# A change to a kernel

A Trainium2 kernel in raw Bass. Each change is traced through the code before it is run; then its result is given, and at the end why.

## The inputs

From the reference program:

~~~python
kernel_name = 'mk_gnn_resnorm_d4_gnn_r32_33bad8'
~~~

The reference program's inputs, by name, type and shape:

~~~text
x: float32 [3125, 256]
src: int32 [53125]
dst: int32 [53125]
edge_attr_16: float32 [53125, 16]
edge_attr_4: float32 [53125, 4]
edge_attr_64: float32 [53125, 64]
L0_gnn_W_message: float32 [320, 256]
L0_gnn_mlp_W0: float32 [256, 256]
L0_gnn_mlp_b0: float32 [256]
L0_gnn_mlp_W1: float32 [256, 256]
L0_gnn_mlp_b1: float32 [256]
L0_gnn_mlp_W2: float32 [256, 256]
L0_gnn_mlp_b2: float32 [256]
L0_gnn_ln_aggr_scale: float32 [256]
L0_gnn_ln_aggr_bias: float32 [256]
L0_gnn_ln_out_scale: float32 [256]
L0_gnn_ln_out_bias: float32 [256]
L1_gnn_W1l: float32 [256, 512]
L1_gnn_W1r: float32 [256, 512]
L1_gnn_a1: float32 [4, 128]
L1_gnn_b1: float32 [512]
L1_gnn_W2l: float32 [512, 256]
L1_gnn_W2r: float32 [512, 256]
L1_gnn_a2: float32 [1, 256]
L1_gnn_b2: float32 [256]
L2_gnn_Wq: float32 [256, 256]
L2_gnn_bq: float32 [256]
L2_gnn_Wk: float32 [256, 256]
L2_gnn_bk: float32 [256]
L2_gnn_Wv: float32 [256, 256]
L2_gnn_bv: float32 [256]
L2_gnn_Wo: float32 [256, 256]
L2_gnn_bo: float32 [256]
L3_gnn_W_up0: float32 [64, 64]
L3_gnn_W_up1: float32 [64, 64]
L3_gnn_M1: float32 [16, 64]
L3_gnn_M2: float32 [64, 64]
L3_gnn_M3: float32 [64, 64]
L3_gnn_M4: float32 [64, 256]
L3_gnn_W_lin0: float32 [64, 64]
L3_gnn_W_lin1: float32 [64, 64]
L3_gnn_Wsc0: float32 [64, 64]
L3_gnn_Wsc1: float32 [64, 64]
L3_gnn_Wc0: float32 [64, 5]
L3_gnn_Wc1: float32 [64, 4]
L3_gnn_WB0: float32 [64, 64]
L3_gnn_WB1: float32 [64, 64]
L3_gnn_gamma0: float32 [64]
L3_gnn_beta0: float32 [64]
L3_gnn_gamma1: float32 [64]
~~~

## The kernel

This version passes the check below. Parts that the changes do not touch are left out, as marked.

~~~python
from contextlib import ExitStack
import numpy as np
import concourse.bass as bass
from concourse import mybir
ALU = mybir.AluOpType
ACT = mybir.ActivationFunctionType
AX = mybir.AxisListType
F32 = mybir.dt.float32
I32 = mybir.dt.int32
P = 128
N_NODES = 3125
N_EDGES = 53125
D = 256
D_EA64, D_EA16 = 64, 16
WN = -(-N_NODES // P)
CW = 5
CHUNKS = WN // CW
NP = WN * P
WX = WN + 1
J = 4
NB = 4
GE = P * J
# ... lines 23 to 30 left out
SLOPE = 0.2
# ... lines 32 to 38 left out
        self.groups, self.edges = groups, groups * GE
        self.key, self.other = key, other
        self.key_around = dram(name + "_key_f", (self.edges + 2,))
        self.key_f = self.key_around[1:self.edges + 1]
# ... lines 43 to 50 left out
class Stages:
    def __init__(self, sem, names):
        self.sem, self.names = sem, list(names)
        self.n = len(self.names)
        self.start = NB * self.n
    def at(self, name, step):
        return (step + NB) * self.n + self.names.index(name) + 1
class Chain:
    def __init__(self, sem, names):
        self.sem, self.names = sem, list(names)
    def at(self, name):
        return self.names.index(name) + 1
def settle(eng):
    eng.nop(nofuse=True)
def column(v):
    return v.rearrange("(p a) -> p a", a=1)
def row_everywhere(v):
    return v.rearrange("(a n) -> a n", a=1).broadcast_to([P, v.shape[-1]])
# ... lines 69 to 71 left out
        sb = lambda n, s, d=F32: ctx.enter_context(nc.sbuf_tensor(tag + n, s, d))
        sem = lambda n: ctx.enter_context(nc.semaphore(tag + n))
# ... lines 74 to 97 left out
        loaded, stored, listed = sem("st_loaded"), sem("st_stored"), sem("st_listed")
        pool_done, dve_done, pe_done = sem("st_pool"), sem("st_dve"), sem("st_pe")
        block = ctx.enter_context(nc.Block())
# ... lines 101 to 114 left out
        def _(pool):
            nc.gpsimd.iota(m.iota[:, :], [[1, P]], base=0, channel_multiplier=0,
                           allow_small_or_imprecise_dtypes=True).then_inc(pool_done, 1)
            nc.gpsimd.iota(m.node[:, :], [[P, WX]], base=0, channel_multiplier=1,
                           allow_small_or_imprecise_dtypes=True).then_inc(pool_done, 1)
            nc.gpsimd.iota(m.base[:, :], [[P, WX]], base=0, channel_multiplier=0,
                           allow_small_or_imprecise_dtypes=True).then_inc(pool_done, 1)
            nc.gpsimd.iota(k_i[:, :], [[1, KC]], base=0, channel_multiplier=KC).then_inc(pool_done, 1)
        @block.tensor
        def _(pe):
            pe.wait_ge(dve_done, 12)
            nc.tensor.matmul(ps[:, 0:NG + 1], count_b[:, :], below[:, :], start=True, stop=True)
            nc.tensor.matmul(ps[:, 256:256 + NG], wmin_b[:, :], m.ident[0:NG, 0:NG],
                             start=True, stop=True).then_inc(pe_done, 1)
# ... lines 129 to 131 left out
            def link(ins):
                n[0] += 1
                ins.then_inc(dve_done, 1)
                dve.wait_ge(dve_done, n[0])
# ... lines 136 to 169 left out
def drive(eng, o, front, back=None):
# ... lines 171 to 179 left out
def window_of(eng, o, k):
    return eng.value_load(o.wk[0:1, bass.ds(k, 1)], min_val=0, max_val=WX - 1)
def group_of(eng, o, k):
    return eng.value_load(o.gk[0:1, bass.ds(k, 1)], min_val=0, max_val=o.groups - 1)
def over_groups(eng, n, front=None, middle=None, back=None):
# ... lines 185 to 196 left out
def edge_sums(nc, m, o, tag, table, W, total, attr=None, prob=None, H=1):
    with ExitStack() as ctx:
        sb = lambda n, s, d=F32: [ctx.enter_context(nc.sbuf_tensor(f"{tag}_{n}{b}", s, d)) for b in range(NB)]
        sem = lambda n: ctx.enter_context(nc.semaphore(f"{tag}_{n}"))
        A = attr.shape[-1] if attr is not None else 0
        idx, key_c = sb("idx", [P, J], I32), sb("key_c", [P, J])
        attrs = sb("attr", [P, J, A]) if A else None
        probs = sb("prob", [P, J, H]) if prob is not None else None
        rel, hot, rows = sb("rel", [P, J]), sb("hot", [P, J, P]), sb("rows", [P, J, table.shape[-1]])
        sums = [ctx.enter_context(nc.psum_tensor(f"{tag}_sums{b}", [P, 512], F32)) for b in range(2)] * 2
        loaded = [sem(f"loaded{b}") for b in range(NB)]
        gathered = [m.dma_sem(f"{tag}_gathered{b}") for b in range(NB)]
        hots = Stages(sem("hots"), ["rel", "hot"])
        weighed = Stages(sem("weighed"), [f"tile{j}" for j in range(J)])
        pe_s = Stages(sem("pe"), ["sum"])
        merges = Stages(sem("merges"), ["merged"])
        zeroed = sem("zeroed")
        loads = 2 + (attr is not None) + (prob is not None)
        block = ctx.enter_context(nc.Block())
# ... lines 216 to 221 left out
                    sp.wait_ge(pe_s.sem, pe_s.at("sum", k - NB))
# ... lines 223 to 232 left out
        def _(pool):
            nc.gpsimd.memset(total[:, :, :], 0.0).then_inc(zeroed, 1)
            def front(k, i, b):
                pool.wait_ge(loaded[b], 16 * loads * (i + 1))
                pool.wait_ge(pe_s.sem, pe_s.at("sum", k - NB))
                settle(pool)
                for j in range(J):
                    pool.indirect_dma_start(
                        out=rows[b][:, j, :], out_offset=None, in_=table,
                        in_offset=bass.IndirectOffsetOnAxis(ap=idx[b][:, j:j + 1], axis=0)).then_inc(gathered[b], 16)
            drive(pool, o, front)
# ... lines 244 to 247 left out
                pe.wait_ge(hots.sem, hots.at("hot", k))
# ... lines 249 to 270 left out
                dve.wait_ge(hots.sem, hots.at("rel", k))
                dve.wait_ge(pe_s.sem, pe_s.at("sum", k - NB))
# ... lines 273 to 284 left out
            def back(k, i, b):
                w = window_of(dve, o, k)
                dve.wait_ge(pe_s.sem, pe_s.at("sum", k))
                dve.wait_ge(merges.sem, merges.at("merged", k - 1))
                a = total[:, bass.ds(w, 1), :].rearrange("p a c -> p (a c)")
                nc.vector.tensor_tensor(a, a, sums[b][:, 0:W + A], ALU.add).then_inc(merges.sem, 1)
            drive(dve, o, front, back)
def sort_edges(nc, m, o, tag):
    NG, EP = o.groups, o.edges
    with ExitStack() as ctx:
        one = lambda n, s, d=F32: ctx.enter_context(nc.sbuf_tensor(f"{tag}_{n}", s, d))
        two = lambda n, s, d=F32: [one(f"{n}{b}", s, d) for b in range(2)]
        bank = lambda n: ctx.enter_context(nc.psum_tensor(f"{tag}_{n}", [P, 512], F32))
        sem = lambda n: ctx.enter_context(nc.semaphore(f"{tag}_{n}"))
        run = two("run", [P, J, WX])
        lower = one("lower", [P, P])
        C = EP // P
        CB = max(n for n in range(1, 24) if C % (2 * n) == 0)
        with ExitStack() as first:
# ... lines 304 to 318 left out
            def _(sp):
                sp.dma_start(pair_all[:, :, :], o.unsorted.rearrange("(p c) t -> p c t", p=P)).then_inc(loaded, 16)
                sp.wait_ge(dve_done, 8)
                sp.dma_start(o.cols.rearrange("(p c) t -> p c t", p=P), cols[:, :, :]).then_inc(stored, 16)
                sp.dma_start(o.key_in_f.rearrange("(p c) -> p c", p=P), flat[0][:, :]).then_inc(stored, 16)
                sp.dma_start(o.key_in_lo.rearrange("(p c) -> p c", p=P), flat[1][:, :]).then_inc(stored, 16)
                sp.wait_ge(stored, 48)
            @block.gpsimd
            def _(pool):
                nc.gpsimd.memset(zero[:, :], 0.0).then_inc(loaded, 1)
                nc.gpsimd.memset(ones[:, :], 1.0).then_inc(loaded, 1)
# ... lines 330 to 343 left out
            def _(dve):
                n = [0]
                def link(ins):
                    n[0] += 1
                    ins.then_inc(dve_done, 1)
                    dve.wait_ge(dve_done, n[0])
# ... lines 350 to 359 left out
                with dve.Fori(0, C // CB // 2) as i:
                    for b in range(2):
                        dve.wait_ge(counted, 2 * i + b + 1)
                        part = bass.ds((2 * i + b) * CB, CB)
# ... lines 364 to 375 left out
        with ExitStack() as second:
            tmp = lambda n, s, d=F32: second.enter_context(nc.sbuf_tensor(f"{tag}_{n}", s, d))
            two = lambda n, s, d=F32: [tmp(f"{n}{b}", s, d) for b in range(2)]
            pair, col = two("pair", [P, J, 2], I32), two("col", [P, J, 3])
            row_r, lo_r = two("row_r", [P, GE]), two("lo_r", [P, GE])
            hot, hot_t, high = two("hot", [P, J, P]), two("hot_t", [P, J, P]), two("high", [P, J, WX])
            tied = tmp("tied", [P, J, P])
            tie, place = two("tie", [P, J]), tmp("place", [P, J])
            at_sel = tmp("at_sel", [P, J, WX])
            place_i = two("place_i", [P, J], I32)
            hist, at = [second.enter_context(nc.psum_tensor(f"{tag}_hist{b}", [P, 512], F32)) for b in range(2)], \
                [second.enter_context(nc.psum_tensor(f"{tag}_at{b}", [P, 512], F32)) for b in range(2)]
            loaded = [sem(f"b_loaded{b}") for b in range(2)]
# ... lines 389 to 395 stand in the diff
            @block.sync
            def _(sp):
# ... lines 398 to 404 stand in the diff
                    sp.wait_ge(pool_s.sem, pool_s.at("scattered", k - 2))
                    sp.dma_start(pair[b][:, :, :], o.unsorted[part, :].rearrange("(p j) t -> p j t", j=J)).then_inc(pair_loaded[b], 16)
                over_groups(sp, NG, front)
            @block.gpsimd
            def _(pool):
                pool.sem_inc(pool_s.sem, pool_s.start)
                def front(k, i, b):
                    pool.wait_ge(pair_loaded[b], 16 * (i + 1))
                    pool.wait_ge(back_s.sem, back_s.at("placed", k))
# ... lines 414 to 418 left out
                def back(k, i, b):
                    pool.wait_ge(scattered[b], 16 * J * (i + 1))
                    pool.sem_inc(pool_s.sem, 1)
                over_groups(pool, NG, front, back=back)
            @block.tensor
            def _(pe):
                pe.sem_inc(hist_s.sem, hist_s.start)
                pe.sem_inc(at_s.sem, at_s.start)
                def front(k, i, b):
                    pe.wait_ge(front_s.sem, front_s.at("hots", k))
                    pe.wait_ge(back_s.sem, back_s.at(f"run{J}", k - 2))
                    for j in range(J):
                        mm = nc.tensor.matmul(hist[b][:, j * WX:(j + 1) * WX], hot[b][:, j, :], high[b][:, j, :], start=True, stop=True)
                    mm.then_inc(hist_s.sem, 1)
                def back(k, i, b):
                    pe.wait_ge(back_s.sem, back_s.at("picked", k - 2))
                    pe.wait_ge(back_s.sem, back_s.at(f"run{J}", k))
                    for j in range(J):
                        mm = nc.tensor.matmul(at[b][:, j * WX:(j + 1) * WX], hot_t[b][:, j, :], run[b][:, j, :], start=True, stop=True)
                    mm.then_inc(at_s.sem, 1)
                over_groups(pe, NG, front=front, middle=back)
            @block.vector
            def _(dve):
                dve.sem_inc(front_s.sem, front_s.start)
                dve.sem_inc(back_s.sem, back_s.start)
                def front(k, i, b):
                    dve.wait_ge(loaded[b], 48 * (i + 1))
# ... lines 446 to 453 stand in the diff
                        ins = nc.vector.scalar_tensor_tensor(tied[:, j, :], row_r[b][:, :].rearrange("p (e j) -> p j e", j=J)[:, j, :],
                                                             col[b][:, j, 0:1], lower[:, :], ALU.is_equal, ALU.mult, accum_out=tie[b][:, j:j + 1])
                    ins.then_inc(front_s.sem, 1)
                def middle(k, i, b):
                    dve.wait_ge(hist_s.sem, hist_s.at("hist", k))
                    dve.wait_ge(back_s.sem, back_s.at(f"run{J}", k - 1))
                    for j in range(J):
                        to = run[b][:, j + 1, :] if j < J - 1 else run[1 - b][:, 0, :]
                        if j == J - 1:
                            dve.wait_ge(at_s.sem, at_s.at("at", k - 1))
                        nc.vector.tensor_tensor(to, run[b][:, j, :], hist[b][:, j * WX:(j + 1) * WX], ALU.add).then_inc(back_s.sem, 1)
                        dve.wait_ge(back_s.sem, back_s.at(f"run{j + 1}", k))
                def back(k, i, b):
                    def link(name, ins):
                        ins.then_inc(back_s.sem, 1)
                        dve.wait_ge(back_s.sem, back_s.at(name, k))
                    dve.wait_ge(front_s.sem, front_s.at("tie", k))
# ... lines 471 to 479 stand in the diff
            pair_all, row, col = tmp("pairs", [P, C, 2], I32), tmp("row", [P, C], I32), tmp("col_s", [P, C], I32)
            loaded, split, stored = sem("c_loaded"), sem("c_split"), sem("c_stored")
            ends = tmp("ends", [1, 2])
            block = third.enter_context(nc.Block())
            @block.sync
            def _(sp):
                sp.dma_start(pair_all[:, :, :], o.sorted.rearrange("(p c) t -> p c t", p=P)).then_inc(loaded, 16)
                sp.wait_ge(split, 3)
                sp.dma_start(o.key.rearrange("(p c) -> p c", p=P), row[:, :]).then_inc(stored, 16)
                sp.dma_start(o.other.rearrange("(p c) -> p c", p=P), col[:, :]).then_inc(stored, 16)
                sp.dma_start(o.key_around[0:1].rearrange("(a c) -> a c", a=1), ends[:, 0:1]).then_inc(stored, 16)
                sp.dma_start(o.key_around[EP + 1:EP + 2].rearrange("(a c) -> a c", a=1), ends[:, 1:2]).then_inc(stored, 16)
                sp.wait_ge(stored, 64)
            @block.vector
            def _(dve):
                nc.vector.memset(ends[:, :], -1.0).then_inc(split, 1)
                dve.wait_ge(loaded, 16)
                nc.vector.tensor_copy(row[:, :], pair_all[:, :, 0:1].rearrange("p c a -> p (c a)")).then_inc(split, 1)
                nc.vector.tensor_copy(col[:, :], pair_all[:, :, 1:2].rearrange("p c a -> p (c a)")).then_inc(split, 1)
def edge_scores(nc, m, o, tag, H, C, source, target, scores, att=None):
    W, JH = H * C, J * H
    TW = W + H if att is not None else W
    with ExitStack() as ctx:
        two = lambda n, s, d=F32: [ctx.enter_context(nc.sbuf_tensor(f"{tag}_{n}{b}", s, d)) for b in range(2)]
        sem = lambda n: ctx.enter_context(nc.semaphore(f"{tag}_{n}"))
        idx = two("idx", [P, J, 2], I32)
        near, far = two("near", [P, J, TW]), two("far", [P, J, TW])
        part = two("part", [P, JH])
        loaded = [sem(f"loaded{b}") for b in range(2)]
        gathered = [m.dma_sem(f"{tag}_gathered{b}") for b in range(2)]
        sums = Stages(sem("sums"), [f"sum{j}" for j in range(J)])
        relus = Stages(sem("relus"), [f"relu{j}" for j in range(J)])
        done = Stages(sem("done"), ["part", "score"])
        block = ctx.enter_context(nc.Block())
        @block.sync
        def _(sp):
            pairs = o.sorted.rearrange("(p c) t -> p c t", p=P)
            def front(k, i, b):
                sp.wait_ge(sums.sem, sums.at("sum0", k - 2))
                sp.dma_start(idx[b][:, :, :], pairs[:, bass.ds(k * J, J), :]).then_inc(loaded[b], 16)
            over_groups(sp, o.groups, front)
        @block.gpsimd
        def _(pool):
            def front(k, i, b):
                pool.wait_ge(loaded[b], 16 * (i + 1))
                pool.wait_ge(done.sem, done.at("score", k - 2))
                settle(pool)
                for j in range(J):
                    for t, (to, table) in enumerate(((near, target), (far, source))):
                        pool.indirect_dma_start(
                            out=to[b][:, j, :], out_offset=None, in_=table,
                            in_offset=bass.IndirectOffsetOnAxis(ap=idx[b][:, j, t:t + 1], axis=0)).then_inc(gathered[b], 16)
            over_groups(pool, o.groups, front)
        @block.scalar
        def _(act):
            def back(k, i, b):
                for j in range(J):
                    act.wait_ge(sums.sem, sums.at(f"sum{j}", k))
                    nc.scalar.activation(near[b][:, j, 0:W], near[b][:, j, 0:W], ACT.Relu).then_inc(relus.sem, 1)
            if att is not None:
                act.sem_inc(relus.sem, relus.start)
                over_groups(act, o.groups, back=back)
        @block.vector
        def _(dve):
            for s in (sums, done):
                dve.sem_inc(s.sem, s.start)
            def back(k, i, b):
# ... lines 547 to 550 left out
                if att is None:
                    dve.wait_ge(sums.sem, sums.at(f"sum{J - 1}", k))
                    nc.vector.tensor_reduce(part[b][:, :], near[b][:, :, :].rearrange("p j (h c) -> p (j h) c", h=H), AX.X, ALU.add).then_inc(done.sem, 1)
                    dve.wait_ge(done.sem, done.at("part", k))
                    settle(dve)
                    nc.vector.tensor_copy(scores[:, bass.ds(k * J, J), :].rearrange("p j h -> p (j h)"), part[b][:, :]).then_inc(done.sem, 1)
                else:
                    for j in range(J):
                        dve.wait_ge(relus.sem, relus.at(f"relu{j}", k))
                        settle(dve)
                        for h in range(H):
                            span = near[b][:, j, h * C:(h + 1) * C]
                            r = j * H + h
                            ins = nc.vector.tensor_tensor_reduce(span, span, att[:, h * C:(h + 1) * C], 1.0 - SLOPE, 0.0,
                                                                 ALU.mult, ALU.add, part[b][:, r:r + 1])
                    ins.then_inc(done.sem, 1)
                    dve.wait_ge(done.sem, done.at("part", k))
# ... lines 568 to 574 stand in the diff
        sem = lambda n: ctx.enter_context(nc.semaphore(f"{tag}_{n}"))
        key, before, after = one("key", [P, C]), one("before", [P, C]), one("after", [P, C])
        first, last = one("first", [P, C]), one("last", [P, C])
        fence = one("fence", [P, C])
# ... lines 579 to 585 left out
        loaded, stored = sem("loaded"), sem("stored")
# ... lines 587 to 592 left out
        pe_s = Chain(sem("pe"), ["any"] + [f"{s}_{n}" for s in passes for n in ("row", "column")])
        act_s = Chain(sem("act"), ["exp"])
        block = ctx.enter_context(nc.Block())
        @block.sync
# ... lines 597 to 602 stand in the diff
        @block.tensor
        def _(pe):
            pe.wait_ge(dve_s.sem, dve_s.at("any_last"))
            nc.tensor.matmul(turned[0:H, 0:P], any_first[:, :].broadcast_to([P, H]), m.ident[:, :], start=True, stop=True)
            nc.tensor.matmul(turned[0:H, P:2 * P], any_last[:, :].broadcast_to([P, H]), m.ident[:, :], start=True, stop=True).then_inc(pe_s.sem, 1)
# ... lines 608 to 613 left out
        def _(act):
            act.wait_ge(dve_s.sem, dve_s.at("arg"))
            nc.scalar.activation(scores[:, :, :], scores[:, :, :], ACT.Exp).then_inc(act_s.sem, 1)
        @block.vector
        def _(dve):
            def link(name, ins):
                ins.then_inc(dve_s.sem, 1)
                dve.wait_ge(dve_s.sem, dve_s.at(name))
# ... lines 622 to 626 left out
            def scan(s, out, data0, data1, neutral, op0, op1, row, step):
# ... lines 628 to 633 left out
                                                              neutral, op0, op1))
                link(f"{s}_shift", nc.vector.tensor_copy(rows_in[:, :], carried[:, 0:P] if step > 0 else carried[:, 2:P + 2]))
# ... lines 636 to 642 stand in the diff
            link("same_after", nc.vector.tensor_tensor(same_after[:, :], key[:, :], after[:, :], ALU.is_equal))
            link("fence", nc.vector.tensor_scalar(fence[:, :], first[:, :], -BIG, None, ALU.mult))
            link("any_first", nc.vector.tensor_reduce(any_first[:, :], first[:, :], AX.X, ALU.max))
# ... lines 646 to 656 left out
            scan("sum", up, same_before, scores, 0.0, ALU.mult, ALU.add, row_first, 1)
            link("sum_at_last", nc.vector.tensor_tensor(up[:, :, :], up[:, :, :], last_b, ALU.mult))
# ... lines 659 to 670 stand in the diff
    for w in range(CW):
        ins = nc_of(dve).vector.bn_stats(nb.stats[:, w, :], src[:, w, :])
# ... lines 673 to 675 left out
        ins = nc_of(dve).vector.bn_aggr(nb.moments[:, w, :], nb.stats[:, w, :])
# ... lines 677 to 681 left out
        ins = nc_of(dve).vector.tensor_scalar(dst[:, w, :], src[:, w, :], nb.moments[:, w, 0:1], nb.rstd[:, w:w + 1], ALU.subtract, ALU.mult)
# ... lines 683 to 729 left out
def keep_linear(act, pe_s, act_s, c, turn, stages, widths, H):
    act.wait_ge(pe_s.sem, pe_s.at("lin", c))
    both = turn[:, 0, 0:CW * 2 * H].rearrange("p (w t h) -> p w t h", w=CW, t=2)
    for o in range(2):
        ins = nc_of(act).scalar.copy(stages[o][:, :, widths[o]:widths[o] + H], both[:, :, o, :])
    ins.then_inc(act_s.sem, 1)
def chunk_rows(table, c):
    return table[bass.ds(c * CW * P, CW * P), :].rearrange("(w p) n -> p w n", p=P)
def nodes_0(nc, m, agg, source, target, att, H, C):
    with ExitStack() as ctx:
        one = lambda n, s, d=F32: ctx.enter_context(nc.sbuf_tensor(f"n0_{n}", s, d))
        sem = lambda n: ctx.enter_context(nc.semaphore(f"n0_{n}"))
# ... lines 742 to 746 left out
        stage = [one(f"stage{o}", [P, CW, 512 + H]) for o in range(2)]
# ... lines 748 to 752 left out
        rows = {n: one(n, [P, D]) for n in ("ln_aggr_scale", "ln_aggr_bias", "ln_out_scale", "ln_out_bias")}
        w_l, w_r = one("w_l", [P, 2, 512]), one("w_r", [P, 2, 512])
        turn = ctx.enter_context(nc.psum_tensor("n0_turn", [P, 16, P], F32))
        mlp_ps = turn[:, :, :].rearrange("p (b t) c -> p b (t c)", b=4)[:, :, 0:CW * P // 2]
        ring = ctx.enter_context(nc.psum_tensor("n0_ring", [P, 3, 512], F32))
        flat = ring[:, :, :].rearrange("p b c -> p (b c)")[:, 0:CW * D].rearrange("p (w c) -> p w c", w=CW)
        weights_in, taken, stored, lin_ready = sem("weights"), sem("taken"), sem("stored"), sem("lin_ready")
        pe_s = Stages(sem("pe"), ["sums_t", "msg", "h_t", "mlp0", "mlp1", "mlp2", "out", "x_t", "lin"] + project_stages(2))
        act_s = Stages(sem("act"), ["sums_t", "a_std", "h_t", "mlp0", "mlp1", "mlp2", "b_std", "c_std", "x_t", "lin"] + project_stages(2))
# ... lines 762 to 764 left out
        block = ctx.enter_context(nc.Block())
# ... lines 766 to 794 left out
                pe.wait_ge(act_s.sem, act_s.at("lin", c - 1))
# ... lines 796 to 872 left out
                def link(name, ins):
                    ins.then_inc(dve_s.sem, 1)
                    dve.wait_ge(dve_s.sem, dve_s.at(name, c))
# ... lines 876 to 894 left out
def nodes_att(nc, m, tag, total, W, bias, outs, w_out=None, w_in=None, b_in=None, own=None, own_scale=1.0, residual=True,
              next_att=None):
    LH = next_att[1] if next_att else 0
# ... lines 898 to 900 left out
    widths = [v.shape[-1] for v in w_in] if w_in else [D, D]
    with ExitStack() as ctx:
        one = lambda n, s, d=F32: ctx.enter_context(nc.sbuf_tensor(f"{tag}_{n}", s, d))
# ... lines 904 to 910 stand in the diff
        ones_row = one("ones", [1, P])
        w_sb = [one(f"w{o}", [P, KI, n]) for o, n in enumerate(widths)] if w_in else [one("w3", [C3, 4, 2, C3])]
        b_sb = [one(f"b{o}", [1, n]) for o, n in enumerate(widths)] if b_in else []
# ... lines 914 to 916 left out
        turn = ctx.enter_context(nc.psum_tensor(f"{tag}_turn", [P, 20, P], F32))
        ring = ctx.enter_context(nc.psum_tensor(f"{tag}_ring", [P, 3, 512], F32))
        flat = ring[:, :, :].rearrange("p b c -> p (b c)")[:, 0:CW * D].rearrange("p (w c) -> p w c", w=CW)
        weights_in, stored, ready, lin_ready = sem("weights"), sem("stored"), sem("ready"), sem("lin_ready")
        n_outs = 2 if w_in else 1
        first = ["y_t", "out"] if w_out is not None else []
        pe_s = Stages(sem("pe"), first + ["x_t"] + (["lin"] if next_att else []) + project_stages(n_outs))
        act_s = Stages(sem("act"), first[:1] + (["c_std"] if residual else []) + ["x_t"] + (["lin"] if next_att else []) + project_stages(n_outs))
        dve_s = Stages(sem("dve"), ["taken", "biased"]
                       + (["xr"] + norm_stages("c") + ["kept"] if residual else ["relu"]))
        block = ctx.enter_context(nc.Block())
        n_in = 1 + (2 if w_in else 8) + len(b_sb) + (w_out is not None)
        @block.sync
        def _(sp):
            load = lambda to, of: sp.dma_start(to, of).then_inc(weights_in, 16)
# ... lines 932 to 949 left out
        def _(pool):
            nc.gpsimd.memset(ones_row[:, :], 1.0).then_inc(ready, 1)
# ... lines 952 to 973 left out
                pe.wait_ge(act_s.sem, act_s.at("lin" if next_att else "x_t", c - 1))
# ... lines 975 to 999 left out
        def _(act):
            act.sem_inc(act_s.sem, act_s.start)
            act.sem_inc(stored, 16 * len(outs))
            with act.Fori(0, CHUNKS) as c:
                if w_out is not None:
                    act.wait_ge(pe_s.sem, pe_s.at("y_t", c))
                    nc.scalar.copy(y_t[:, :, :], turn[:, 0:KI * CW, :]).then_inc(act_s.sem, 1)
                if residual:
                    standard_deviation(act, dve_s, act_s, c, "c", nb)
                act.wait_ge(pe_s.sem, pe_s.at("x_t", c))
# ... lines 1010 to 1022 stand in the diff
                        to_own = own[:, bass.ds(c * CW + w, 1), :].rearrange("p a n -> p (a n)")
                        nc.scalar.copy(to_own.rearrange("p (i c) -> p i c", i=4), both[:, :, 1, :]).then_inc(act_s.sem, 1)
        @block.vector
        def _(dve):
            dve.sem_inc(dve_s.sem, dve_s.start)
# ... lines 1028 to 1031 left out
                def link(name, ins):
                    ins.then_inc(dve_s.sem, 1)
                    dve.wait_ge(dve_s.sem, dve_s.at(name, c))
# ... lines 1035 to 1053 left out
                    link("relu", nc.vector.tensor_scalar(y[:, :, :], y[:, :, :], 0.0, None, ALU.max))
def reload_steps(nc, o):
    with ExitStack() as ctx:
        listed = ctx.enter_context(nc.semaphore("relisted"))
        block = ctx.enter_context(nc.Block())
        @block.sync
        def _(sp):
            sp.dma_start(o.gk[:, :], o.gk_d.rearrange("(a k) -> a k", a=1)).then_inc(listed, 16)
            sp.dma_start(o.wk[:, :], o.wk_d.rearrange("(a k) -> a k", a=1)).then_inc(listed, 16)
            sp.wait_ge(listed, 32)
def edge_messages(nc, m, o, table, total):
    with ExitStack() as ctx:
        one = lambda n, s, d=F32: ctx.enter_context(nc.sbuf_tensor(f"e3_{n}", s, d))
        two = lambda n, s, d=F32: [one(f"{n}{b}", s, d) for b in range(2)]
        bank = lambda n, w=512: ctx.enter_context(nc.psum_tensor(f"e3_{n}", [P, w], F32))
        sem = lambda n: ctx.enter_context(nc.semaphore(f"e3_{n}"))
        many = lambda n, s, d=F32: [one(f"{n}{b}", s, d) for b in range(NB)]
        idx, dst_c = many("idx", [P, J], I32), many("dst_c", [P, J])
        sh, rbf = many("sh", [P, J, 4]), many("rbf", [2 * D_EA16, GE // 2])
        rows = many("rows", [P, J, D])
        rel, hot = two("rel", [P, J]), two("hot", [P, J, P])
# ... lines 1075 to 1085 left out
        weights_in, zeroed = sem("weights"), sem("zeroed")
        loaded = [sem(f"loaded{b}") for b in range(NB)]
        gathered = [m.dma_sem(f"e3_gathered{b}") for b in range(NB)]
# ... lines 1089 to 1092 left out
        block = ctx.enter_context(nc.Block())
# ... lines 1094 to 1118 left out
            def front(k, i, b):
                pool.wait_ge(loaded[b], 64 * (i + 1))
                settle(pool)
                for j in range(J):
                    pool.indirect_dma_start(
                        out=rows[b][:, j, :], out_offset=None, in_=table,
                        in_offset=bass.IndirectOffsetOnAxis(ap=idx[b][:, j:j + 1], axis=0)).then_inc(gathered[b], 16)
# ... lines 1126 to 1142 left out
            def back(k, i, b):
                pe.wait_ge(dve_b.sem, dve_b.at("merged", k - 2))
                pe.wait_ge(dve_b.sem, dve_b.at("m1", k))
                for j in range(J):
                    mm = nc.tensor.matmul(sums[b % 2][:, 0:D], hot[b % 2][:, j, :], message[b % 2][:, j, :, :].rearrange("p t c -> p (t c)"),
                                          start=(j == 0), stop=(j == J - 1))
                mm.then_inc(pe_b.sem, 1)
# ... lines 1150 to 1173 left out
                def link(name, ins):
                    ins.then_inc(dve_f.sem, 1)
                    dve.wait_ge(dve_f.sem, dve_f.at(name, k))
                w = window_of(dve, o, k)
                dve.wait_ge(loaded[b], 64 * (i + 1))
                link("rel", nc.vector.tensor_scalar(rel[b % 2][:, :], dst_c[b][:, :], m.base[:, bass.ds(w, 1)], None, ALU.subtract))
                dve.wait_ge(pe_b.sem, pe_b.at("sum", k - 2))
# ... lines 1181 to 1189 left out
                def link(name, ins):
                    ins.then_inc(dve_b.sem, 1)
                    dve.wait_ge(dve_b.sem, dve_b.at(name, k))
# ... lines 1193 to 1198 left out
                dve.wait_ge(pe_b.sem, pe_b.at("sum", k - 2))
# ... lines 1200 to 1208 left out
                dve.wait_ge(pe_b.sem, pe_b.at("sum", k))
# ... lines 1210 to 1213 left out
def nodes_3(nc, m, total, own, out):
    with ExitStack() as ctx:
        one = lambda n, s, d=F32: ctx.enter_context(nc.sbuf_tensor(f"n4_{n}", s, d))
# ... lines 1217 to 1285 left out
                    def link(name, ins):
                        ins.then_inc(dve_s.sem, 1)
                        dve.wait_ge(dve_s.sem, dve_s.at(name, c))
# ... lines 1289 to 1314 left out
        with ExitStack() as second:
# ... lines 1316 to 1342 left out
            def _(pool):
                nc.gpsimd.memset(ones[:, :], 1.0).then_inc(ready, 1)
# ... lines 1345 to 1363 left out
            def _(act):
                act.sem_inc(act_s.sem, act_s.start)
                act.wait_ge(stat, 5)
                nc.scalar.activation(root[:, :, :], moment[:, :, :], ACT.Sqrt).then_inc(act_done, 1)
                with act.Fori(0, CHUNKS) as c:
                    standard_deviation(act, dve_s, act_s, c, "c", nb)
            @block.vector
            def _(dve):
                n = [0]
                def stage(ins):
# ... lines 1374 to 1401 left out
                    def link(name, ins):
                        ins.then_inc(dve_s.sem, 1)
                        dve.wait_ge(dve_s.sem, dve_s.at(name, c))
# ... lines 1405 to 1417 left out
def build(nc, a, out):
    m = Model(a)
    dram = lambda n, s, d=F32: nc.dram_tensor(n, s, d, kind="Internal").ap()
# ... lines 1421 to 1428 stand in the diff
        sb = lambda n, s, d=F32: ctx.enter_context(nc.sbuf_tensor(n, s, d))
        m.dma_sem = lambda n: ctx.enter_context(nc.semaphore(n))
        m.ident, m.iota = sb("ident", [P, P]), sb("iota", [P, P])
        m.node, m.base = sb("node", [P, WX]), sb("base", [P, WX])
        gk, wk = sb("gk", [1, KMAX], I32), sb("wk", [1, KMAX], I32)
        for n, o in (("as_given", as_given), ("by_dst", by_dst), ("by_row", by_row)):
            o.gk, o.wk, o.rounds = gk, wk, sb(f"{n}_rounds", [1, 1], I32)
# ... lines 1436 to 1462 stand in the diff
        nodes_3(nc, m, total, own, out)
def clear_semaphores(nc):
    done = sorted(nc.released_uncleared_semaphores)
    nc.gpsimd.sem_clear(range(done[0], done[-1] + 1))
    nc.all_engine_barrier()
def load_nodes(nc, m, att, targets):
    with ExitStack() as ctx:
        loaded, zeroed = ctx.enter_context(nc.semaphore("x_loaded")), ctx.enter_context(nc.semaphore("x_zeroed"))
# ... lines 1471 to 1473 left out
        def _(sp):
            sp.dma_start(m.xs[:, :, :], m.inputs["x"].rearrange("(w p) d -> p w d", p=P)).then_inc(loaded, 16)
            sp.dma_start(att["a1"][:, :], row_everywhere(m.inputs["L1_a1"])).then_inc(loaded, 16)
            sp.dma_start(att["a2"][:, :], row_everywhere(m.inputs["L1_a2"])).then_inc(loaded, 16)
            sp.wait_ge(zeroed, 1)
            for t in targets:
                sp.dma_start(t[NP:NP + P, :], zeros[:, 0:t.shape[-1]]).then_inc(loaded, 16)
            sp.wait_ge(loaded, 16 * (3 + len(targets)))
        @block.gpsimd
        def _(pool):
            nc.gpsimd.memset(zeros[:, :], 0.0).then_inc(zeroed, 1)
# ... lines 1485 to 1515 left out
~~~

## The check

Each version is built for the chip and then run in the instruction-level simulator with its race detector on. The run must end, and the outputs must be finite and agree with the reference within bounds. A version can fail by a data race, a semaphore race, a deadlock, NaN or inf, wrong values, a read of memory that it has not written, or a refusal by the build. The simulator fills memory that was never written with NaN and refuses most reads of bytes that still belong to an earlier tile. The race detector takes semaphore waits and drains, with what follows from them, as order. Queue order serves between TensorE's matmuls and transposes, except in the row-tile case below; on another engine it does not order a compute instruction's write after an earlier compute instruction's read, whatever the distance. It also counts as data races, when nothing orders them, two engines on one PSUM bank and 32-partition quadrant, reads included; two matmuls from different row tiles of one tiling mode into one bank and quadrant; and two Pool instructions in which different Q7 cores both read or both write the same 16 partitions, the cores being counted from each operand's start partition. A wait on an engine's compute instruction covers its earlier compute instructions. Most reads of SBUF or PSUM bytes last written under another tensor's name are refused, padding included.

## Change 1, to the kernel above

~~~diff
--- before.py
+++ after.py
@@ -389,7 +389,7 @@
             pair_loaded = [sem(f"b_pair_loaded{b}") for b in range(2)]
             scattered = [m.dma_sem(f"{tag}_b_scattered{b}") for b in range(2)]
             front_s = Stages(sem("b_front"), ["hot_t", "hots", "tie"])
-            back_s = Stages(sem("b_back"), [f"run{j}" for j in range(1, J + 1)] + ["picked", "place", "ranked", "placed"])
+            back_s = Stages(sem("b_back"), [f"run{j}" for j in range(1, J + 1)] + ["picked", "place", "placed"])
             hist_s, at_s = Stages(sem("b_hist"), ["hist"]), Stages(sem("b_at"), ["at"])
             pool_s = Stages(sem("b_pool"), ["scattered"])
             block = second.enter_context(nc.Block())
@@ -398,7 +398,6 @@
                 def front(k, i, b):
                     part = bass.ds(k * GE, GE)
                     sp.wait_ge(front_s.sem, front_s.at("tie", k - 2))
-                    sp.wait_ge(back_s.sem, back_s.at("picked", k - 2))
                     sp.dma_start(col[b][:, :, :], o.cols[part, :].rearrange("(p j) t -> p j t", j=J)).then_inc(loaded[b], 16)
                     sp.dma_start(row_r[b][:, :], row_everywhere(o.key_in_f[part])).then_inc(loaded[b], 16)
                     sp.dma_start(lo_r[b][:, :], row_everywhere(o.key_in_lo[part])).then_inc(loaded[b], 16)
@@ -446,8 +445,8 @@
                     dve.wait_ge(at_s.sem, at_s.at("at", k - 2))
                     nc.vector.tensor_scalar(hot_t[b][:, :, :], lo_r[b][:, :].rearrange("p (e j) -> p j e", j=J),
                                             m.node[:, 0:1], None, ALU.is_equal).then_inc(front_s.sem, 1)
-                    for j in range(J):
-                        nc.vector.tensor_scalar(hot[b][:, j, :], m.iota[:, :], col[b][:, j, 1:2], None, ALU.is_equal)
+                    nc.vector.tensor_tensor(hot[b][:, :, :], m.iota[:, :].unsqueeze(1).broadcast_to([P, J, P]),
+                                            col[b][:, :, 1:2].broadcast_to([P, J, P]), ALU.is_equal)
                     nc.vector.tensor_tensor(high[b][:, :, :], m.iota[:, 0:WX].unsqueeze(1).broadcast_to([P, J, WX]),
                                             col[b][:, :, 2:3].broadcast_to([P, J, WX]), ALU.is_equal).then_inc(front_s.sem, 1)
                     for j in range(J):
@@ -471,9 +470,8 @@
                     dve.wait_ge(at_s.sem, at_s.at("at", k))
                     link("picked", nc.vector.tensor_tensor(at_sel[:, :, :], at[b][:, 0:J * WX].rearrange("p (j w) -> p j w", j=J), high[b][:, :, :], ALU.mult))
                     link("place", nc.vector.tensor_reduce(place[:, :], at_sel[:, :, :], AX.X, ALU.add))
-                    link("ranked", nc.vector.tensor_tensor(place[:, :], place[:, :], tie[b][:, :], ALU.add))
                     dve.wait_ge(pool_s.sem, pool_s.at("scattered", k - 2))
-                    link("placed", nc.vector.tensor_copy(place_i[b][:, :], place[:, :]))
+                    link("placed", nc.vector.tensor_tensor(place_i[b][:, :], place[:, :], tie[b][:, :], ALU.add))
                 over_groups(dve, NG, front, middle, back)
         with ExitStack() as third:
             tmp = lambda n, s, d=F32: third.enter_context(nc.sbuf_tensor(f"{tag}_{n}", s, d))
@@ -568,7 +566,129 @@
                     nc.vector.tensor_tensor(scores[:, bass.ds(k * J, J), :], part[b][:, :].rearrange("p (j h) -> p j h", j=J),
                                             near[b][:, :, W:W + H], ALU.add).then_inc(done.sem, 1)
             over_groups(dve, o.groups, back=back)
-def segment_softmax(nc, m, o, tag, H, scores, prob):
+def edge_scores_by_window(nc, m, o, tag, H, C, source, own, scores_d, att=None):
+    W, JH = H * C, J * H
+    G = o.groups
+    with ExitStack() as ctx:
+        one = lambda n, s, d=F32: ctx.enter_context(nc.sbuf_tensor(f"{tag}_{n}", s, d))
+        sem = lambda n: ctx.enter_context(nc.semaphore(f"{tag}_{n}"))
+        some = lambda c, n, s, d=F32: [one(f"{n}{b}", s, d) for b in range(c)]
+        idx, key_c, key_r = some(NB, "idx", [P, J], I32), some(NB, "key_c", [P, J]), some(NB, "key_r", [P, GE])
+        rows = some(NB, "rows", [P, J, source.shape[-1]])
+        hot_t, inside = some(2, "hot_t", [P, J, P]), some(2, "inside", [P, J])
+        rel, not_below = some(2, "rel", [P, J]), some(2, "not_below", [P, J])
+        mixed, part, lin = one("mixed", [P, J, W]), one("part", [P, JH]), one("lin", [P, JH])
+        scores = one("scores", [P, G * J, H])
+        at_edge = [ctx.enter_context(nc.psum_tensor(f"{tag}_at_edge{j}", [P, 512], F32)) for j in range(J)]
+        loaded = [sem(f"loaded{b}") for b in range(NB)]
+        gathered = [m.dma_sem(f"{tag}_gathered{b}") for b in range(NB)]
+        zeroed, stored = sem("zeroed"), sem("stored")
+        hots = Stages(sem("hots"), (["rel", "not_below", "inside"] if att is not None else []) + ["hot_t"])
+        owns = Stages(sem("owns"), [f"own{j}" for j in range(J)])
+        relus = Stages(sem("relus"), [f"relu{j}" for j in range(J)])
+        done = Stages(sem("done"), [f"sum{j}" for j in range(J)] + (["lin"] if att is not None else []) + ["part"]
+                      + (["lin_added", "masked"] if att is not None else []) + ["score"])
+        block = ctx.enter_context(nc.Block())
+        @block.sync
+        def _(sp):
+            def front(k, i, b):
+                g = group_of(sp, o, k)
+                part = bass.ds(g * GE, GE)
+                sp.wait_ge(done.sem, done.at("score", k - NB))
+                sp.dma_start(idx[b][:, :], o.other[part].rearrange("(p j) -> p j", j=J)).then_inc(loaded[b], 16)
+                sp.dma_start(key_c[b][:, :], o.key_f[part].rearrange("(p j) -> p j", j=J)).then_inc(loaded[b], 16)
+                sp.dma_start(key_r[b][:, :], row_everywhere(o.key_f[part])).then_inc(loaded[b], 16)
+            drive(sp, o, front)
+            sp.wait_ge(stored, 1)
+            sp.dma_start(scores_d.rearrange("(g p j) h -> p g (j h)", p=P, j=J), scores[:, :, :].rearrange("p (g j) h -> p g (j h)", j=J)).then_inc(stored, 16)
+            sp.wait_ge(stored, 17)
+        @block.gpsimd
+        def _(pool):
+            nc.gpsimd.memset(scores[:, :, :], 0.0).then_inc(zeroed, 1)
+            nc.gpsimd.memset(own[:, WX - 1, :], 0.0).then_inc(zeroed, 1)
+            def front(k, i, b):
+                pool.wait_ge(loaded[b], 48 * (i + 1))
+                settle(pool)
+                for j in range(J):
+                    pool.indirect_dma_start(
+                        out=rows[b][:, j, :], out_offset=None, in_=source,
+                        in_offset=bass.IndirectOffsetOnAxis(ap=idx[b][:, j:j + 1], axis=0)).then_inc(gathered[b], 16)
+            drive(pool, o, front)
+        @block.tensor
+        def _(pe):
+            pe.sem_inc(owns.sem, owns.start)
+            pe.wait_ge(zeroed, 2)
+            def front(k, i, b):
+                w = window_of(pe, o, k)
+                pe.wait_ge(hots.sem, hots.at("hot_t", k))
+                for j in range(J):
+                    pe.wait_ge(done.sem, done.at("lin" if att is not None else f"sum{j}", k - 1))
+                    nc.tensor.matmul(at_edge[j][:, 0:own.shape[-1]], hot_t[b % 2][:, j, :], own[:, bass.ds(w, 1), :].rearrange("p a c -> p (a c)"),
+                                     start=True, stop=True).then_inc(owns.sem, 1)
+            drive(pe, o, front)
+        @block.scalar
+        def _(act):
+            def back(k, i, b):
+                for j in range(J):
+                    act.wait_ge(done.sem, done.at(f"sum{j}", k))
+                    nc.scalar.activation(mixed[:, j, :], mixed[:, j, :], ACT.Relu).then_inc(relus.sem, 1)
+            if att is not None:
+                act.sem_inc(relus.sem, relus.start)
+                drive(act, o, None, back)
+        @block.vector
+        def _(dve):
+            for s in (hots, done):
+                dve.sem_inc(s.sem, s.start)
+            dve.wait_ge(zeroed, 2)
+            def front(k, i, b):
+                w = window_of(dve, o, k)
+                dve.wait_ge(loaded[b], 48 * (i + 1))
+                if att is not None:
+                    nc.vector.tensor_scalar(rel[b % 2][:, :], key_c[b][:, :], m.base[:, bass.ds(w, 1)], None, ALU.subtract).then_inc(hots.sem, 1)
+                    dve.wait_ge(hots.sem, hots.at("rel", k))
+                    nc.vector.tensor_scalar(not_below[b % 2][:, :], rel[b % 2][:, :], 0.0, None, ALU.is_ge).then_inc(hots.sem, 1)
+                    dve.wait_ge(hots.sem, hots.at("not_below", k))
+                    nc.vector.scalar_tensor_tensor(inside[b % 2][:, :], rel[b % 2][:, :], float(P), not_below[b % 2][:, :], ALU.is_lt, ALU.mult).then_inc(hots.sem, 1)
+                dve.wait_ge(owns.sem, owns.at(f"own{J - 1}", k - 2))
+                nc.vector.tensor_scalar(hot_t[b % 2][:, :, :], key_r[b][:, :].rearrange("p (e j) -> p j e", j=J),
+                                        m.node[:, bass.ds(w, 1)], None, ALU.is_equal).then_inc(hots.sem, 1)
+            def back(k, i, b):
+                def link(name, ins):
+                    ins.then_inc(done.sem, 1)
+                    dve.wait_ge(done.sem, done.at(name, k))
+                g = group_of(dve, o, k)
+                dve.wait_ge(gathered[b], 16 * J * (i + 1))
+                dve.wait_ge(done.sem, done.at("part", k - 1))
+                for j in range(J):
+                    dve.wait_ge(owns.sem, owns.at(f"own{j}", k))
+                    nc.vector.tensor_tensor(mixed[:, j, :], rows[b][:, j, 0:W], at_edge[j][:, 0:W],
+                                            ALU.add if att is not None else ALU.mult).then_inc(done.sem, 1)
+                if att is None:
+                    dve.wait_ge(done.sem, done.at(f"sum{J - 1}", k))
+                    link("part", nc.vector.tensor_reduce(part[:, :], mixed[:, :, :].rearrange("p j (h c) -> p (j h) c", h=H), AX.X, ALU.add))
+                else:
+                    for j in range(J):
+                        ins = nc.vector.tensor_tensor(lin[:, j * H:(j + 1) * H], rows[b][:, j, W:W + H], at_edge[j][:, W:W + H], ALU.add)
+                    ins.then_inc(done.sem, 1)
+                    for j in range(J):
+                        dve.wait_ge(relus.sem, relus.at(f"relu{j}", k))
+                        settle(dve)
+                        for h in range(H):
+                            span = mixed[:, j, h * C:(h + 1) * C]
+                            r = j * H + h
+                            ins = nc.vector.tensor_tensor_reduce(span, span, att[:, h * C:(h + 1) * C], 1.0 - SLOPE, 0.0,
+                                                                 ALU.mult, ALU.add, part[:, r:r + 1])
+                    link("part", ins)
+                    link("lin_added", nc.vector.tensor_tensor(part[:, :], part[:, :], lin[:, :], ALU.add))
+                    inside_h = inside[b % 2][:, :].unsqueeze(2).broadcast_to([P, J, H])
+                    part_h = part[:, :].rearrange("p (j h) -> p j h", j=J)
+                    link("masked", nc.vector.tensor_tensor(part_h, part_h, inside_h, ALU.mult))
+                here = scores[:, bass.ds(g * J, J), :]
+                nc.vector.tensor_tensor(here, here, part[:, :].rearrange("p (j h) -> p j h", j=J), ALU.add).then_inc(done.sem, 1)
+                dve.wait_ge(done.sem, done.at("score", k))
+            drive(dve, o, front, back)
+            dve.sem_inc(stored, 1)
+def segment_softmax(nc, m, o, tag, H, scores, prob, load):
     C = o.edges // P
     with ExitStack() as ctx:
         one = lambda n, s, d=F32: ctx.enter_context(nc.sbuf_tensor(f"{tag}_{n}", s, d))
@@ -597,6 +717,8 @@
         def _(sp):
             for to, shift in ((key, 1), (before, 0), (after, 2)):
                 sp.dma_start(to[:, :], o.key_around[shift:shift + o.edges].rearrange("(p c) -> p c", p=P)).then_inc(loaded, 16)
+            if load:
+                sp.dma_start(scores[:, :, :], prob.rearrange("(p c) h -> p c h", p=P)).then_inc(loaded, 16)
             sp.wait_ge(dve_s.sem, dve_s.at("prob"))
             sp.dma_start(prob.rearrange("(p c) h -> p c h", p=P), scores[:, :, :]).then_inc(stored, 16)
             sp.wait_ge(stored, 16)
@@ -636,7 +758,7 @@
                 dve.wait_ge(pe_s.sem, pe_s.at(f"{s}_column"))
                 link(f"{s}_initial", nc.vector.tensor_copy(initial[:, :], turned[:, 0:H]))
                 scans(f"{s}_all", out, data0, data1, initial, op0, op1, step)
-            dve.wait_ge(loaded, 48)
+            dve.wait_ge(loaded, 64 if load else 48)
             link("first", nc.vector.tensor_tensor(first[:, :], key[:, :], before[:, :], ALU.not_equal))
             link("same_before", nc.vector.tensor_tensor(same_before[:, :], key[:, :], before[:, :], ALU.is_equal))
             link("last", nc.vector.tensor_tensor(last[:, :], key[:, :], after[:, :], ALU.not_equal))
@@ -659,12 +781,15 @@
             scan("sum_back", down, same_after, up, 0.0, ALU.mult, ALU.add, row_last, -1)
             link("inverse", nc.vector.reciprocal(down[:, :, :], down[:, :, :]))
             link("prob", nc.vector.tensor_tensor(scores[:, :, :], scores[:, :, :], down[:, :, :], ALU.mult))
-def attention(nc, m, o, tag, H, C, source, target, value, prob, total, att=None):
+def attention_probs(nc, m, o, tag, H, C, source, target, prob, att=None):
+    in_sbuf = len(target.shape) == 3
     with ExitStack() as ctx:
+        if in_sbuf:
+            edge_scores_by_window(nc, m, o, f"{tag}s", H, C, source, target, prob, att)
         scores = ctx.enter_context(nc.sbuf_tensor(f"{tag}_scores", [P, o.edges // P, H], F32))
-        edge_scores(nc, m, o, f"{tag}s", H, C, source, target, scores, att)
-        segment_softmax(nc, m, o, f"{tag}m", H, scores, prob)
-    edge_sums(nc, m, o, f"{tag}v", value, H * C, total, prob=prob, H=H)
+        if not in_sbuf:
+            edge_scores(nc, m, o, f"{tag}s", H, C, source, target, scores, att)
+        segment_softmax(nc, m, o, f"{tag}m", H, scores, prob, load=in_sbuf)
 def norm_stages(t):
     return [f"{t}_stats", f"{t}_moments", f"{t}_eps", f"{t}_rstd", f"{t}_normed"]
 def layer_norm(dve, link, act_s, c, t, src, dst, nb, eps):
@@ -904,7 +1029,7 @@
         sem = lambda n: ctx.enter_context(nc.semaphore(f"{tag}_{n}"))
         y = one("y", [P, CW, W])
         x_t = one("x_t", [P, KX * CW, P])
-        stage = [one(f"stage{o}", [P, CW, widths[o] + LH]) for o in range(2 if w_in else 1)]
+        stage = [one("stage", [P, CW, widths[0] + LH])]
         if next_att:
             w_lin = LinearWeights(one, KI, LH, next_att[2])
         bias_row = one("bias", [P, bias.shape[-1]])
@@ -1010,13 +1135,13 @@
                 nc.scalar.copy(x_t[0:PX, :, :], turn[0:PX, 0:KX * CW, :]).then_inc(act_s.sem, 1)
                 act.wait_ge(stored, 16 * len(outs) * (c + 1))
                 if next_att:
-                    keep_linear(act, pe_s, act_s, c, turn, stage, widths, LH)
+                    keep_linear(act, pe_s, act_s, c, turn, (stage[0], own[:, bass.ds(c * CW, CW), :]), widths, LH)
                 for w in range(CW):
                     act.wait_ge(pe_s.sem, pe_s.at(f"proj{w}_0", c))
                     if w_in:
                         nc.scalar.copy(stage[0][:, w, 0:widths[0]], ring[:, (2 * w) % 3, 0:widths[0]]).then_inc(act_s.sem, 1)
                         act.wait_ge(pe_s.sem, pe_s.at(f"proj{w}_1", c))
-                        nc.scalar.mul(stage[1][:, w, 0:widths[1]], ring[:, (2 * w + 1) % 3, 0:widths[1]], own_scale).then_inc(act_s.sem, 1)
+                        nc.scalar.mul(own[:, bass.ds(c * CW + w, 1), 0:widths[1]].rearrange("p a n -> p (a n)"), ring[:, (2 * w + 1) % 3, 0:widths[1]], own_scale).then_inc(act_s.sem, 1)
                     else:
                         both = ring[:, w % 3, :].rearrange("p (i t c) -> p i t c", i=4, t=2)
                         nc.scalar.copy(stage[0][:, w, :].rearrange("p (i c) -> p i c", i=4), both[:, :, 0, :])
@@ -1421,8 +1546,8 @@
     as_given = Order(dram, "as_given", NG, a["dst"], a["src"])
     by_dst, by_row = Sorted(dram, "by_dst", NGS, a["pairs_by_dst"]), Sorted(dram, "by_row", NG, a["pairs_by_row"])
     source_1, target_1 = dram("source_1", (NP, 512 + 4)), dram("target_1", (NP + P, 512 + 4))
-    source_2, target_2 = dram("source_2", (NP, 256 + 1)), dram("target_2", (NP + P, 256 + 1))
-    table_k, table_v, table_q = dram("table_k", (NP, 256)), dram("table_v", (NP, 256)), dram("table_q", (NP + P, 256))
+    source_2 = dram("source_2", (NP, 256 + 1))
+    table_k, table_v = dram("table_k", (NP, 256)), dram("table_v", (NP, 256))
     table_up = dram("table_up", (NP, 256))
     prob_1, prob_2, prob_3 = dram("prob_1", (EPS, 4)), dram("prob_2", (EPS, 1)), dram("prob_3", (EP, 8))
     with ExitStack() as ctx:
@@ -1436,27 +1561,31 @@
         att = {"a1": sb("att1", [P, 512]), "a2": sb("att2", [P, 256])}
         build_steps(nc, m, as_given, "d_")
         m.xs = sb("xs", [P, WN, D])
-        load_nodes(nc, m, att, (target_1, target_2, table_q))
-        own = sb("own", [P, WX, D])
+        load_nodes(nc, m, att, (target_1,))
+        own_1 = sb("own", [P, WX, D + 1])
+        own = own_1[:, :, 0:D]
         with ExitStack() as life:
             agg = life.enter_context(nc.sbuf_tensor("agg", [P, WX, D + D_EA64], F32))
             edge_sums(nc, m, as_given, "e0", a["x"], D, agg, attr=a["ea64"])
             nodes_0(nc, m, agg, source_1, target_1, att["a1"], 4, 128)
         sort_edges(nc, m, by_dst, "sd")
         build_steps(nc, m, by_dst, "s_")
+        attention_probs(nc, m, by_dst, "a1", 4, 128, source_1, target_1, prob_1, att["a1"])
         with ExitStack() as life:
             total = life.enter_context(nc.sbuf_tensor("total_1", [P, WX, 512], F32))
-            attention(nc, m, by_dst, "a1", 4, 128, source_1, target_1, source_1, prob_1, total, att["a1"])
-            nodes_att(nc, m, "n1", total, 512, a["L1_b1"], [(source_2, 0, 0, 257), (target_2, 1, 0, 257)],
+            edge_sums(nc, m, by_dst, "a1v", source_1, 512, total, prob=prob_1, H=4)
+            nodes_att(nc, m, "n1", total, 512, a["L1_b1"], [(source_2, 0, 0, 257)], own=own_1,
                       w_in=(a["L1_W2l"], a["L1_W2r"]), residual=False, next_att=(att["a2"], 1, 256))
         total = sb("total", [P, WX, D])
-        attention(nc, m, by_dst, "a2", 1, 256, source_2, target_2, source_2, prob_2, total, att["a2"])
-        nodes_att(nc, m, "n2", total, 256, a["L1_b2"], [(table_k, 0, 0, 256), (table_v, 0, 256, 512), (table_q, 1, 0, 256)],
+        attention_probs(nc, m, by_dst, "a2", 1, 256, source_2, own_1, prob_2, att["a2"])
+        edge_sums(nc, m, by_dst, "a2v", source_2, 256, total, prob=prob_2)
+        nodes_att(nc, m, "n2", total, 256, a["L1_b2"], [(table_k, 0, 0, 256), (table_v, 0, 256, 512)], own=own,
                   w_in=(a["L2_Wkv"], a["L2_Wq"]), b_in=(a["L2_bkv"], a["L2_bq"]), own_scale=float(32 ** -0.5))
         clear_semaphores(nc)
         sort_edges(nc, m, by_row, "sr")
         build_steps(nc, m, by_row, "r_")
-        attention(nc, m, by_row, "a3", 8, 32, table_k, table_q, table_v, prob_3, total)
+        attention_probs(nc, m, by_row, "a3", 8, 32, table_k, own, prob_3)
+        edge_sums(nc, m, by_row, "a3v", table_v, 256, total, prob=prob_3, H=8)
         nodes_att(nc, m, "n3", total, 256, a["L2_bo"], [(table_up, 0, 0, 256)], w_out=a["L2_Wo"], own=own)
         reload_steps(nc, as_given)
         edge_messages(nc, m, as_given, table_up, total)
~~~

### Trace

1. The diff, in order.
 - `back_s` loses "ranked": 7 stages per step instead of 8.
 - SP front in `sort_edges` loses the wait on "picked", k-2.
 - `hot[b]` is made by one broadcast `tensor_tensor` instead of four `tensor_scalar`.
 - "ranked" and the cast merge into one add that writes `place_i[b]` (I32).
 - `edge_scores_by_window` is new: four PSUM banks `at_edge{j}`, 4-deep `idx`, `key_c`, `key_r`, `rows`, 2-deep `hot_t`, `inside`, `rel`, `not_below`, and single `mixed`, `part`, `lin`, `scores`.
 - `segment_softmax` gains `load`: a fourth DMA on `loaded`, with the wait at 64.
 - `attention` becomes `attention_probs`; `edge_sums` is called separately.
 - `nodes_att` keeps one stage; the second projection goes to `own`.
 - `own_1` is [P, 26, 257] and `own` is its first 256 columns; `target_2` and `table_q` go.

2. Removed SP wait. It guarded DMA writes to `col[b]`, `row_r[b]`, `lo_r[b]`. Who reads those? `hot_t` reads `lo_r`, `hot` and `high` read `col`, and the tie instructions read `row_r` and `col`. All are DVE instructions at or before "tie". The remaining `front_s.at("tie", k - 2)` covers them. "picked" reads `high[b]`, which no DMA writes.

3. Did that wait also protect `high[b]` through `loaded`? DVE rewrites `high[b]` in front(k) after "picked" of k-2 read it. Before the change, front(k) waited on a load that waited on picked k-2, so back(k-2) must precede front(k) on DVE, or the passing version would hang. `link("picked", ...)` makes DVE wait for that read. The same holds for `tie[b]`, read by "placed", which is linked. Closed.

4. `hot[b]`: both operands are [P, 4, 128]; `iota` by a middle broadcast, `col[b][:, :, 1:2]` by a last-dimension broadcast, the form already used for `high`. The "hots" increment on `high` follows and covers `hot`. PE's read of `hot[b]` at k-2 ended before DVE passed "hist" of k-2 in its middle. Closed.

5. `place_i[b] = place + tie`. Fp32 inputs holding small integers, compute in fp32 and integer output; the sum is whole, so rounding changes nothing. `place` is linked before the read, and "tie" was waited for at the head of back. The Pool read of `place_i` at k-2 is covered by the "scattered" wait just ahead. Pool waits for "placed" by name, so the new count follows. Closed.

6. New function, initial values. With att, `done` has 9 stages: start 36. PE at k=0 waits "lin" of -1: 3·9+5 = 32, met. DVE front(0) waits own3 of -2: 2·4+4 = 12 against 16, met. SP waits score of -4: 9 against 36, met.

7. Cycle check at k=5. PE needs hot_t(5) and lin(4). DVE front(5) needs own3(3), which needs lin(2). If `drive` issues front(k+1) ahead of back(k), back(2) and back(3) are already issued. SP's load for 5 needs score(1). No cycle at a lead of one. The body of `drive` is left out; `edge_messages` gives some support: its front waits for "sum" k-2, which needs "m1" k-2, raised on `dve_b` in back, so a longer lead would hang there if it uses the same driver.

8. 4-deep buffers. `rows[b]` for k=4 is written by gathers after `loaded[0]` reaches 96. Those loads follow SP's wait on score(0), after every DVE read of `rows[0]`, `key_c[0]`, `key_r[0]`. `idx[0]` was read by gathers that DVE waited for with `gathered[0]` ≥ 64. Each semaphore is per slot, so no later DMA can fill an earlier wait.

9. 2-deep buffers. `rel[0]` for k=2 is rewritten before the own3(0) wait of that front. Is the read by `inside` at k=0 ordered? back(0) waited for own3(0), which PE raises after hot_t(0), which covers the earlier `inside`. `inside[0]` itself was read by "masked" of 0, linked. `hot_t[0]` has its own wait on own3(0). "masked" reads `inside` after own waits that imply hot_t(k). Closed.

10. Single buffers. `mixed[:, j]`: DVE sum, ACT Relu after `sum{j}`, DVE reduction after `relu{j}`, next sum after the wait on "part" k-1. `lin` is written before "lin" and read after the "part" wait, which is higher in the same count. `part` is rewritten only after back(k-1) waited for "score". `scores` read-modify-write is likewise serialised. For att None, the reduction waits `sum3`, and "part" is linked.

11. PSUM. 257 floats fit a 512-float bank. DVE reads `at_edge[j]` after own{j}(k); PE overwrites after "lin" k-1, or after `sum{j}` k-1 without att. PE writing bank 1 while DVE reads bank 0 is no collision. Each DVE instruction has one PSUM tensor input, as the Trainium skill's PSUM page requires.

12. `own`. Who writes window 25? Pool memset, awaited through `zeroed` ≥ 2 by PE and DVE. Windows 0 to 24: n1 writes columns 0:256 by `nc.scalar.mul` and 256:257 by `keep_linear`; n2 rewrites 0:256. For a3, merging a size-1 dimension of step 257 with 256 columns is not contiguous, but `pair_all[:, :, 0:1].rearrange("p c a -> p (c a)")` already merges a size-1 dimension across a gap. The operand stays legal, with partitions in dim 0.

13. Values. `hot_t[node, j, e]` compares key[e·4+j] with node 128w+p, so the matmul selects own[key]. Out of window, the selection is 0: a3's product vanishes, and a2 is masked by `inside`. A group spanning windows is therefore added once per edge. Linear part plus 0.8 times the relu sum equals the old formula; H and W are unchanged. Padding scores can gather extra finite terms, but their key is a segment of its own.

14. Store and reload. `stored` gets 1 only after DVE waited for its last "score", then 16 from the DMA issued after SP's wait on 1; 17 needs both. The skill's DMA page advises a dedicated semaphore starting at 0 and multiples of 16. The full 16 is still needed for 17, and no second DMA shares the count. Edge g·512+4p+j is stored at that index and reloaded as (p c). DVE waits for 64 = 4·16 before using scores; the later prob store follows "prob".

15. `nodes_att`: outs all name stage 0 and `stored` scales with `len(outs)`; the n1 stage is 257 wide, n2 512. `attention_probs` for a1 no longer overlaps `total_1`. Space: the a2 window pass needs roughly 35 KB beside about 107 KB; `own` grows by 104 bytes while n1's stage shrinks by 5140. Neither is near the limit.

16. `drive(act, o, None, back)` needs `drive` to accept no front. Its lines are left out and do not decide the verdict.

17. Forecast: no printed line leads to a fault. The riskiest new access is the rewrite of `rel[b % 2]` and `inside[b % 2]` in front; back's wait on `owns.at(f"own{j}", k)` and `link("masked", ...)` close it. The version is expected to pass, with the unseen `drive` as the main uncertainty.

Verdict before the run: it passes the check (chance of passing: 80 in 100).

### Result

The version passed the check.

## Why change 1 passed

A near version failed with a data race:

~~~text
RaceCondition: Single-core race (core 0)
WRITE(a2s_rel) without proper synchronization with prior op READ(a2s_rel) which is DVE instruction #8328, but this WRITE is only synchronized with DVE instructions through #8327.
Prior Instruction I-4553 : DVE TensorScalarPtr wait:S[a2s_hots]>=18 out=[dt.float32@a2s_inside0_set:[[4, 128], [1, 4]]] in=[dt.float32@a2s_rel_set:[[4, 128], [1, 4]], 128, dt.float32@a2s_not_below_set:[[4, 128], [1, 4]]] op0=AluOpType.is_lt reverse0=False op1=AluOpType.mult reverse1=False apply_transpose=False is_tensor_scalar_addr=False is_scalar_tensor_tensor=True is_tensor_tensor_scan=False negate_second_output=False  update:S[a2s_hots]++1
[cut]
~~~

From that version to this one:

~~~diff
--- before.py
+++ after.py
@@ -577,5 +577,5 @@
         rows = some(NB, "rows", [P, J, source.shape[-1]])
         hot_t, inside = some(2, "hot_t", [P, J, P]), some(2, "inside", [P, J])
-        rel, not_below = one("rel", [P, J]), one("not_below", [P, J])
+        rel, not_below = some(2, "rel", [P, J]), some(2, "not_below", [P, J])
         mixed, part, lin = one("mixed", [P, J, W]), one("part", [P, JH]), one("lin", [P, JH])
         scores = one("scores", [P, G * J, H])
@@ -645,9 +645,9 @@
                 dve.wait_ge(loaded[b], 48 * (i + 1))
                 if att is not None:
-                    nc.vector.tensor_scalar(rel[:, :], key_c[b][:, :], m.base[:, bass.ds(w, 1)], None, ALU.subtract).then_inc(hots.sem, 1)
+                    nc.vector.tensor_scalar(rel[b % 2][:, :], key_c[b][:, :], m.base[:, bass.ds(w, 1)], None, ALU.subtract).then_inc(hots.sem, 1)
                     dve.wait_ge(hots.sem, hots.at("rel", k))
-                    nc.vector.tensor_scalar(not_below[:, :], rel[:, :], 0.0, None, ALU.is_ge).then_inc(hots.sem, 1)
+                    nc.vector.tensor_scalar(not_below[b % 2][:, :], rel[b % 2][:, :], 0.0, None, ALU.is_ge).then_inc(hots.sem, 1)
                     dve.wait_ge(hots.sem, hots.at("not_below", k))
-                    nc.vector.scalar_tensor_tensor(inside[b % 2][:, :], rel[:, :], float(P), not_below[:, :], ALU.is_lt, ALU.mult).then_inc(hots.sem, 1)
+                    nc.vector.scalar_tensor_tensor(inside[b % 2][:, :], rel[b % 2][:, :], float(P), not_below[b % 2][:, :], ALU.is_lt, ALU.mult).then_inc(hots.sem, 1)
                 dve.wait_ge(owns.sem, owns.at(f"own{J - 1}", k - 2))
                 nc.vector.tensor_scalar(hot_t[b % 2][:, :, :], key_r[b][:, :].rearrange("p (e j) -> p j e", j=J),
~~~

The tightest place is the reuse of `rel` in the DVE front. `inside` reads it, and the next instruction to touch it is the subtract of a later front. The check does not let DVE queue order put a write after an earlier read; a semaphore wait or an explicit drain has to cover the read.

With `rel, not_below = one(...)`, the subtract of the next front overwrote the one `a2s_rel`. The message names the pair: the prior reader is the `is_lt`/`mult` instruction writing `a2s_inside0`, DVE instruction #8328, and the write is synchronized only through #8327. The front waits for "rel" and "not_below", but not for "inside" before the next step's write.

With `some(2, ...)` and `b % 2`, that slot is rewritten two steps later. Between the two, back(k) on DVE passes `dve.wait_ge(owns.sem, owns.at(f"own{j}", k))`. PE raises `owns` for step k only after `pe.wait_ge(hots.sem, hots.at("hot_t", k))`, and `hot_t` follows `inside` on DVE; a wait on an engine's compute instruction covers its earlier compute instructions. So the read is ordered before the write. The rule comes from the check's statement and the message; the order of front(k+2) after back(k) rests on `drive`, whose lines are left out, and the pass agrees with it.

On a chip. No chip run of this version is shown, and a pass in the simulator leaves that open.

The trace in hindsight. The forecast was right. Step 9 decided it: it followed `rel[0]` from the `inside` read through `hot_t` and `own3` to the rewrite two steps later.

Recounted: `done` with att has 4+1+1+2+1 = 9 stages, start 36, and "lin" of -1 is 27+5 = 32; `own3` of -2 is 8+4 = 12 against 16; the stage shrinks by 5·257·4 = 5140 bytes and `own` grows by 26·4 = 104.

Steps 7, 9 and 16 lean on `drive`, which is left out, and step 15's space figures are partial; the pass settles the lead, the missing front, the space and step 12's `own` view for the check.

To carry over. When a DVE scratch buffer is reused across pipelined steps, find the wait or explicit drain between its last read and the next write; a second slot helps only if a completed wait or drain, here the wait on PE's `owns` answering `hot_t`, falls inside the longer reuse distance.
